# A change to a kernel

A Trainium2 kernel in raw Bass. Each change is traced through the code before it is run; then its result is given, and at the end why.

## The reference

~~~python
import numpy as np
import jax
import jax.numpy as jnp
def _softmax(x, axis=-1):
    return jax.nn.softmax(x, axis=axis)
def _gelu(x):
    return jax.nn.gelu(x, approximate=True)
def _silu(x):
    return jax.nn.silu(x)
def _sigmoid(x):
    return jax.nn.sigmoid(x)
def _layernorm(x, axis=-1, eps=1e-05):
    m = jnp.mean(x, axis=axis, keepdims=True)
    v = jnp.var(x, axis=axis, keepdims=True)
    return (x - m) / jnp.sqrt(v + eps)
def _scatter_add(tgt, idx, src, axis=0):
    return tgt.at[idx].add(src)
def _segment_sum(src, seg, n):
    return jax.ops.segment_sum(src, seg, n)
kernel_name = 'mk_xattn_seq_d1_seqx_r4_df9f0c'
def setup_inputs(seed: int=0):
    np.random.seed(seed)
    _w = jnp.asarray
    def _rec_inputs():
        import jax
        import jax.numpy as jnp
        _rk = jax.random.key(seed)
        x = -0.000296 + 1 * jax.random.normal(jax.random.fold_in(_rk, 1), (16, 256, 320), jnp.float32)
        _lenS = 256 - jax.random.randint(jax.random.fold_in(_rk, 7), (16,), 0, max(1, 256 // 4) + 1, jnp.int32)
        _lenS2 = 120 - jax.random.randint(jax.random.fold_in(_rk, 8), (16,), 0, max(1, 120 // 4) + 1, jnp.int32)
        _ctx_2048P = jax.random.normal(jax.random.fold_in(_rk, 11), (16, 16, 512), jnp.float32)
        _ctx_2048c = jax.random.dirichlet(jax.random.fold_in(_rk, 511), 0.3 * jnp.ones((16,), jnp.float32), (16, 120))
        _ctx_2048t = jnp.einsum('bsk,bkd->bsd', _ctx_2048c, _ctx_2048P)
        _ctx_2048t = _ctx_2048t * jax.lax.rsqrt(jnp.mean(jnp.square(_ctx_2048t)) + 1e-12) * 0.953939
        ctx_2048 = 0.00100794 + 0.99956 * (_ctx_2048t + 0.3 * jax.random.normal(jax.random.fold_in(_rk, 611), (16, 120, 512), jnp.float32))
        fside_S_0 = jax.random.uniform(jax.random.fold_in(_rk, 12), (256,), jnp.float32, 0.0, 0.999707)
        return (x, ctx_2048, fside_S_0)
    x, ctx_2048, fside_S_0 = _rec_inputs()
    def _L0_xattn_setup():
        import jax, jax.numpy as jnp
        import numpy as np
        import math
        HEADS = 20
        NUM_TOKENS = 4
        SEM_SCALE = 0.5
        IP_SCALE = 1.0
        TEXT_LEN = 77
        def _split_heads(x, B, H, D):
            return x.reshape(B, -1, H, D).transpose(0, 2, 1, 3)
        key = jax.random.key(seed)
        ks = jax.random.split(key, 10)
        B, S, C, CD = (4, 1024, 320, 512)
        def g(k, shape, std=1.0):
            return jax.random.normal(k, shape, dtype=jnp.float32) * std
        return {'hidden_states': g(ks[0], (B, S, C)), 'encoder_hidden_states': g(ks[1], (B, TEXT_LEN + NUM_TOKENS, CD)), 'spatial_mask': jax.random.uniform(ks[2], (S,), dtype=jnp.float32), 'Wq': g(ks[3], (C, C), 1.0 / math.sqrt(C)), 'Wk': g(ks[4], (CD, C), 1.0 / math.sqrt(CD)), 'Wv': g(ks[5], (CD, C), 1.0 / math.sqrt(CD)), 'Wk_ip': g(ks[6], (CD, C), 1.0 / math.sqrt(CD)), 'Wv_ip': g(ks[7], (CD, C), 1.0 / math.sqrt(CD)), 'Wout': g(ks[8], (C, C), 1.0 / math.sqrt(C)), 'bout': jnp.zeros((C,), dtype=jnp.float32)}
    _L0_xattn_all = _L0_xattn_setup()
    _L0_xattn_in = {k: v for k, v in _L0_xattn_all.items() if k in ('Wq', 'Wk', 'Wv', 'Wk_ip', 'Wv_ip', 'Wout', 'bout')}
    del _L0_xattn_all
    return {'x': x, 'ctx_2048': ctx_2048, 'fside_S_0': fside_S_0, 'L0_xattn_Wq': _L0_xattn_in['Wq'], 'L0_xattn_Wk': _L0_xattn_in['Wk'], 'L0_xattn_Wv': _L0_xattn_in['Wv'], 'L0_xattn_Wk_ip': _L0_xattn_in['Wk_ip'], 'L0_xattn_Wv_ip': _L0_xattn_in['Wv_ip'], 'L0_xattn_Wout': _L0_xattn_in['Wout'], 'L0_xattn_bout': _L0_xattn_in['bout']}
def reference(x, ctx_2048, fside_S_0, L0_xattn_Wq, L0_xattn_Wk, L0_xattn_Wv, L0_xattn_Wk_ip, L0_xattn_Wv_ip, L0_xattn_Wout, L0_xattn_bout):
    import jax
    import jax.numpy as jnp
    def _L0_xattn_ref(hidden_states, encoder_hidden_states, spatial_mask, Wq, Wk, Wv, Wk_ip, Wv_ip, Wout, bout):
        import jax, jax.numpy as jnp
        import numpy as np
        import math
        HEADS = 20
        NUM_TOKENS = 4
        SEM_SCALE = 0.5
        IP_SCALE = 1.0
        TEXT_LEN = 77
        def _split_heads(x, B, H, D):
            return x.reshape(B, -1, H, D).transpose(0, 2, 1, 3)
        B, S, C = hidden_states.shape
        D = C // HEADS
        scale = 1.0 / math.sqrt(D)
        residual = hidden_states
        text = encoder_hidden_states[:, :TEXT_LEN]
        ip = encoder_hidden_states[:, TEXT_LEN:]
        q = hidden_states @ Wq
        k_text = text @ Wk
        v_text = text @ Wv
        q_h = _split_heads(q, B, HEADS, D)
        k_h = _split_heads(k_text, B, HEADS, D)
        v_h = _split_heads(v_text, B, HEADS, D)
        logits = jnp.einsum('bhqd,bhkd->bhqk', q_h, k_h) * scale
        probs = jax.nn.softmax(logits, axis=-1)
        text_out = jnp.einsum('bhqk,bhkd->bhqd', probs, v_h)
        text_out = text_out.transpose(0, 2, 1, 3).reshape(B, S, C)
        ip_k = ip @ Wk_ip
        ip_v = ip @ Wv_ip
        ip_k_h = _split_heads(ip_k, B, HEADS, D)
        ip_v_h = _split_heads(ip_v, B, HEADS, D)
        scores = jnp.einsum('bhqd,bhkd->bhqk', q_h, ip_k_h) * scale
        text_probs = jax.nn.softmax(jnp.einsum('bqc,bkc->bqk', q, k_text) * scale, axis=-1)
        q_sem = jnp.einsum('bqk,bkc->bqc', text_probs, text)
        sem = jnp.einsum('bqc,bnc->bqn', q_sem, ip) * scale
        sem = jax.lax.stop_gradient(sem)
        fused = scores + SEM_SCALE * sem[:, None, :, :]
        ip_probs = jax.nn.softmax(fused, axis=-1)
        ip_probs = ip_probs * spatial_mask[None, None, :, None]
        ip_out = jnp.einsum('bhqk,bhkd->bhqd', ip_probs, ip_v_h)
        ip_out = ip_out.transpose(0, 2, 1, 3).reshape(B, S, C)
        hs = text_out + IP_SCALE * ip_out
        out = hs @ Wout + bout
        out = out + residual
        return out
    x = _L0_xattn_ref(x, ctx_2048, fside_S_0, L0_xattn_Wq, L0_xattn_Wk, L0_xattn_Wv, L0_xattn_Wk_ip, L0_xattn_Wv_ip, L0_xattn_Wout, L0_xattn_bout)
    return x
_drawn_inputs = setup_inputs
def setup_inputs(seed=0):
    import zlib
    import numpy as np
    out = dict(_drawn_inputs(seed))
    spreads = {'L0_xattn_bout': (0.0, 0.1)}
    factors = {}
    for name, (base, spread) in spreads.items():
        noise = np.random.default_rng([zlib.crc32(name.encode()), seed]).standard_normal(out[name].shape)
        drawn = base * np.exp(spread * noise) if base else spread * noise
        out[name] = jnp.asarray(drawn.astype(out[name].dtype))
    for name, factor in factors.items():
        out[name] = (out[name] * factor).astype(out[name].dtype)
    return out
~~~

## The kernel

This version passes the check below. Parts that the changes do not touch are left out, as marked.

~~~python
from contextlib import ExitStack
import concourse.bass as bass
from concourse import mybir
F32 = mybir.dt.float32
BF16 = mybir.dt.bfloat16
U16 = mybir.dt.uint16
ALU = mybir.AluOpType
ACT = mybir.ActivationFunctionType
AX_X = mybir.AxisListType.X
B, S, C, CD = 16, 256, 320, 512
H = 20
D = C // H
T, N = 77, 43
TOK = T + N
P = 128
PAIRS = B // 2
Q2 = 2 * S
TOK2 = 2 * TOK
KC = CD // P
CH = [(0, 8), (1, 8), (2, 4)]
ROWS = [D * nh for _, nh in CH]
TILES = Q2 // P
HG = 4
G = H // HG
# ... lines 25 to 28 left out
Q_PART = [0, 0, 0, 1, 1, 2]
K_PART = [0, 1, 2, 0, 1, 0]
SLOTS = len(Q_PART)
R_QK = SLOTS * D
R_SEM = R_QK
R_MAX = R_QK + 1
R_ALL = R_MAX + 6
SEG = 2 * D
VW = H * SEG
VG = [(G + 1) // 2, G // 2]
VH = [HG * SEG * n for n in VG]
# ... lines 40 to 53 stand in the diff
B_ID = 0
B_SELT = B_ID + P
B_SELQ = B_SELT + TOK
B_END = B_SELQ + HG * N
def xattn_kernel(nc, xT, xr, ctxT, fside, wq, wk, wkip, wv, wout, bout, cf, cb, krows, out):
    ctx = ExitStack()
    with ctx:
        def sb(name, shape, dt):
            return ctx.enter_context(nc.sbuf_tensor(name, shape, dt))
        def sem(name):
            return ctx.enter_context(nc.semaphore(name))
# ... lines 65 to 68 left out
        wout_sb = sb("wout_sb", [P, CHUNKS, C], F32)
        bias_sb = sb("bias_sb", [P, C], F32)
# ... lines 71 to 75 left out
        sel_t = cbs[:, B_SELT:B_SELT + TOK]
        sel_q = cbs[:, B_SELQ:B_END]
        weights_exps = sb("weights_exps", [P, 2 * KC * C], F32)
        wk_sb = weights_exps[:, 0:KC * C].rearrange("p (k n) -> p k n", k=KC)
# ... lines 80 to 86 stand in the diff
        hs = ctx_hs_ob[:, 0:CHUNKS * Q2].rearrange("p (g q) -> p g q", g=CHUNKS)
        ob = ctx_hs_ob[:, CHUNKS * Q2:CHUNKS * Q2 + TILES * C].rearrange("p (t n) -> p t n", t=TILES)
        rest = [sb(f"rest{i}", [P, Q2], F32) for i in range(2)]
        k_parts = sb("k_parts", [P, 3, 3, B * TOK], BF16)
        xT_sb = sb("xT_sb", [P, 3, Q2], F32)
        ctx_sb = sb("ctx_sb", [P, KC, TOK2], F32)
        xr_sb = sb("xr_sb", [P, TILES, C], F32)
        q_parts = sb("q_parts", [P, 3, 3, Q2], BF16)
        qpack = [sb(f"qpack{i}", [R_ALL, H, Q2], BF16) for i in range(2)]
        kpack = [sb(f"kpack{i}", [R_ALL, H, TOK2], BF16) for i in range(2)]
        v_sb = [[sb(f"v_sb{i}{u}", [TOK, 2, CHUNKS * HG, 32], F32) for u in range(2)] for i in range(2)]
        sempack = [sb(f"sempack{i}", [P, Q2], BF16) for i in range(2)]
        g_sb = [sb(f"g_sb{u}", [T, 3, N], F32) for u in range(2)]
        sem_low = sb("sem_low", [P, Q2], BF16)
        sem_hi = sb("sem_hi", [P, Q2], BF16)
        sem_mid = sem_hi
        sem_rest = sb("sem_rest", [P, Q2], F32)
        l_max = sb("l_max", [P, TILES], F32)
        l_den = sb("l_den", [P, TILES], F32)
        l_rec = sb("l_rec", [P, TILES], F32)
        l_exp = sb("l_exp", [P, TILES, T], F32)
        pT_sb = sb("pT_sb", [T, Q2], F32)
        m_neg = sb("m_neg", [P, 2, TILES * H], F32)
        z_sum = sb("z_sum", [P, 2, TILES * H], F32)
        z_ln = sb("z_ln", [P, 2, TILES * H], F32)
        m_rest = z_ln
# ... lines 113 to 126 stand in the diff
        l_mm, l_maxed, l_exped, l_normed = sem("l_mm"), sem("l_maxed"), sem("l_exped"), sem("l_normed")
        l_recip = sem("l_recip")
        pT_mm, pT_done, sem_mm = sem("pT_mm"), sem("pT_done"), sem("sem_mm")
        s_hi, s_rest, s_mid, s_pack, s_low = (sem(n) for n in ("s_hi", "s_rest", "s_mid", "s_pack", "s_low"))
        sq_mm, sq_max, sq_sub, sq_exp = sem("sq_mm"), sem("sq_max"), sem("sq_sub"), sem("sq_exp")
        sq_sum, sq_acc, ln_done = sem("sq_sum"), sem("sq_acc"), sem("ln_done")
        m_step, m_split, mT_mm, mT_done = sem("m_step"), sem("m_split"), sem("mT_mm"), sem("mT_done")
# ... lines 134 to 140 stand in the diff
                return
            eng.wait_ge(s, value)
        def run(eng, iteration):
# ... lines 144 to 153 left out
        def _(sp):
# ... lines 155 to 162 left out
            for i in range(2):
                sp.dma_start(kpack[i][R_SEM:R_ALL, :, :].bitcast(U16), krows).then_inc(d_const, 16)
            sp.dma_start(mask_raw[:], fside.rearrange("(a s) -> a s", a=1).broadcast_to((P, S))).then_inc(d_const, 16)
            sp.dma_start(bias_sb[:], bout.rearrange("(a s) -> a s", a=1).broadcast_to((P, C))).then_inc(d_const, 16)
# ... lines 167 to 169 left out
            sp.dma_start(wout_sb[:], wout.rearrange("g p n -> p g n")).then_inc(d_w, 16)
# ... lines 171 to 174 left out
            def iteration(j, q, old, cur, nxt):
                more = not isinstance(j, int) or j + 2 < PAIRS
                if not old and not cur:
                    sp.dma_start(xT_sb[:], xT[0].rearrange("c p q -> p c q")).then_inc(d_xT, 16)
                    sp.dma_start(ctx_sb[:], ctxT[0]).then_inc(d_ctx, 16)
                if nxt:
# ... lines 181 to 196 stand in the diff
                if cur:
                    need(sp, mT_done, j + 1)
                    sp.dma_start(qpack[q][R_MAX:R_ALL, :, :], mT_sb[:, :]).then_inc(d_mrow, 16)
                if nxt and more:
                    need(sp, v_mm, 4 * (j + 2))
                    sp.dma_start(ctx_sb[:], ctxT[j + 2]).then_inc(d_ctx, 16)
                if nxt:
                    need(sp, s_low, j + 2)
                    sp.dma_start(qpack[q ^ 1][R_SEM:R_SEM + 1, :, :],
                                 sem_low[2 * N - 1:2 * N, :].unsqueeze(1).broadcast_to((1, H, Q2))).then_inc(
                                     d_semrow, 16)
                if old:
                    need(sp, o_done, TILES * j)
                    sp.dma_start(out[j - 1], ob).then_inc(d_out, 16)
                if cur:
                    need(sp, o_done, TILES * j)
                    sp.dma_start(xr_sb[:], xr[j]).then_inc(d_xr, 16)
            run(sp, iteration)
            sp.wait_ge(d_out, 16 * PAIRS)
        @block.tensor
        def _(pe):
            def key_group(g, i):
                pe.wait_ge(d_ctx_g[i], 16 * (g // 2 + 1) if isinstance(g, int) else 8 * (g - i) + 16)
                for c, nh in CH:
# ... lines 221 to 226 left out
                    for w, t0, t1 in ((wk_sb, 0, T), (wkip_sb, T, TOK)):
                        for k in range(KC):
                            mm = pe.matmul(ps[:, :, :, t0:t1], w[:, k, P * c:P * c + nr], cg[:, :, k, :, t0:t1],
                                           start=(k == 0), stop=(k == KC - 1), skip_group_check=True)
                    mm.then_inc(k_mm, 1)
# ... lines 232 to 234 left out
            def queries(j, c):
                nr = ROWS[c]
                if c == 0:
                    pe.wait_ge(d_xT, 16 * (j + 2))
                    if not isinstance(j, int) or j >= 0:
# ... lines 240 to 246 stand in the diff
                    mm = pe.matmul(PJ[c % 2][0:nr, :], wq_sb[:, k, P * c:P * c + nr], xT_sb[:, k, :],
                                   start=(k == 0), stop=(k == 2))
                mm.then_inc(q_mm, 1)
            def values(j, u):
                if u == 0:
                    pe.wait_ge(d_ctx, 16 * (j + 2))
                    need(pe, q_rs, 3 * (j + 2))
                else:
                    need(pe, v_done, 4 * (j + 1) + 2)
                    need(pe, g_done, 2 * (j + 1) + 1)
                for half in range(2):
                    for k in range(KC):
                        lhs = ctx_sb[:, k, TOK * u:TOK * (u + 1)]
                        mm = pe.matmul(PJ[half][0:TOK, 0:VH[half]], lhs, wv_sb[:, k, VH[0] * half:VH[0] + VH[1] * half],
                                       start=(k == 0), stop=(k == KC - 1), skip_group_check=True)
                        if half == 1:
# ... lines 263 to 283 stand in the diff
            def semantic(j):
                need(pe, pT_done, j + 2)
                for u in range(2):
# ... lines 287 to 317 stand in the diff
                g, u = STEPS[n]
                if n == 0:
                    need(pe, d_mrow, 16 * j)
                    need(pe, d_semrow, 16 * j)
                for i in range(2):
                    need(pe, exped, N_ST * (j - 1) + 2 * n + i - 1)
                    pe.matmul(ST[i][0:TOK, :].rearrange("p (h q) -> p h q", h=2), sel_t,
                              sempack[q ^ 1][:, S * u:S * (u + 1)].unsqueeze(1).broadcast_to((P, 2, S)),
                              start=True, stop=False, skip_group_check=True)
                    for k in range(2):
                        h = HG * g + 2 * i + k
                        mm = pe.matmul(ST[i][0:TOK, S * k:S * (k + 1)], kpack[q ^ 1][:, h, TOK * u:TOK * (u + 1)],
                                       qpack[q ^ 1][:, h, S * u:S * (u + 1)],
                                       start=False, stop=(k == 1), skip_group_check=True)
                    mm.then_inc(st_mm, 1)
            def value_products(j, q, n):
                g, u = STEPS[n]
                c, e = divmod(g, 2)
                need(pe, masked, N_PV * (j - 1) + n + 1)
                if e == 0:
                    need(pe, hs_done, 2 * CHUNKS * (j - 1) + 2 * c + u)
                for i in range(HG):
                    mm = pe.matmul(NU[32 * i:32 * (i + 1), 0:S], v_sb[q ^ 1][u][:, e, HG * c + i, :], pt[n % 2][:, i, :],
                                   start=(e == 0), stop=(n in NUMS_AT), skip_group_check=True)
                mm.then_inc(pv_mm, 1)
            def project(j, t):
# ... lines 344 to 356 stand in the diff
            pe.wait_ge(d_w, 16 * (2 + KC))
            pe.wait_ge(k_rs, 3 * GROUPS)
            def iteration(j, q, old, cur, nxt):
                for n in range(N_PV):
# ... lines 361 to 385 stand in the diff
                if nxt:
                    text_probs_T(j)
                if old:
                    project(j, 2)
                if nxt:
                    semantic(j)
                if old:
                    project(j, 3)
# ... lines 394 to 399 stand in the diff
                    act.wait_ge(k_mm, n + 1)
                    act.activation(k_parts[0:nr, c, 0, GB * TOK * g:GB * TOK * (g + 1)], PJ[n % 2][0:nr, 0:GB * TOK],
                                   ACT.Copy).then_inc(k_hi, 1)
                    act.wait_ge(k_rs, n + 1)
                    act.activation(k_parts[0:nr, c, 1, GB * TOK * g:GB * TOK * (g + 1)], rest[n % 2][0:nr, 0:GB * TOK],
                                   ACT.Copy).then_inc(k_mid, 1)
            def q_high(j, c):
# ... lines 407 to 412 stand in the diff
                nr = ROWS[c]
                need(act, q_rs, 3 * (j + 1) + c + 1)
                act.activation(q_parts[0:nr, c, 1, :], rest[c % 2][0:nr, :], ACT.Copy).then_inc(q_mid, 1)
            def softmax_exp(j, n):
                if n >= 2:
                    need(act, pv_mm, N_PV * (j - 1) + n - 1)
                for i in range(2):
# ... lines 420 to 440 stand in the diff
                if n == NUMS_AT[0]:
                    need(act, o_mm, TILES * (j - 1))
                act.activation(hs[:, g // 2, S * u:S * (u + 1)], NU[:, 0:S], ACT.Copy).then_inc(hs_done, 1)
            def g_out(j, u):
                if u == 0:
                    need(act, sem_mm, j + 1)
                need(act, v_done, 4 * (j + 1) + 2 * u + 2)
                act.activation(g_sb[u][:], PJ[1][0:T, VH[1]:VH[1] + N].unsqueeze(1).broadcast_to((T, 3, N)), ACT.Copy,
                               scale=SCALE * SEM_SCALE).then_inc(g_done, 1)
            def iteration(j, q, old, cur, nxt):
# ... lines 451 to 489 stand in the diff
                    act.activation(pT_sb[:, :], PJ[1][0:T, :], ACT.Copy).then_inc(pT_done, 1)
                    need(act, sem_mm, j + 2)
                    need(act, s_pack, j + 1)
                    need(act, s_low, j + 1)
                    act.activation(sem_hi[:, :], PJ[0][:, :], ACT.Copy).then_inc(s_hi, 1)
                    need(act, s_rest, j + 2)
                    act.activation(sem_mid[:, :], sem_rest[:, :], ACT.Copy).then_inc(s_mid, 1)
            run(act, iteration)
        @block.vector
        def _(dve):
            dve.wait_ge(d_const, 16 * 6)
            dve.tensor_scalar(mask_sb[:, :], mask_raw[:, :], coef[:, 3:4], coef[:, 2:3], ALU.mult,
                              ALU.add).then_inc(mask_set, 1)
            for g in range(GROUPS):
                for c, nh in CH:
                    nr, n = D * nh, 3 * g + c
                    dve.wait_ge(k_hi, n + 1)
                    need(dve, k_low, n - 1)
# ... lines 508 to 544 stand in the diff
                need(dve, ln_done, j + 1)
                need(dve, mT_mm, j)
                dve.tensor_tensor(m_neg[:, :, :], m_neg[:, :, :], z_ln[:, :, :], ALU.subtract).then_inc(m_step, 1)
                need(dve, m_step, 4 * j + 1)
                dve.tensor_copy(m_parts[:, :, 0], by_tile(m_neg)).then_inc(m_step, 1)
                need(dve, m_step, 4 * j + 2)
                dve.tensor_tensor(by_tile(m_rest), by_tile(m_neg), m_parts[:, :, 0], ALU.subtract).then_inc(m_step, 1)
# ... lines 552 to 555 left out
            def q_remainder(j, c):
                nr = ROWS[c]
                need(dve, q_hi, 3 * (j + 1) + c + 1)
                need(dve, q_low, 3 * (j + 1) + c - 1)
                dve.scalar_tensor_tensor(rest[c % 2][0:nr, :], PJ[c % 2][0:nr, :], SCALE, q_parts[0:nr, c, 0, :],
                                         ALU.mult, ALU.subtract).then_inc(q_rs, 1)
            def values_out(j, q, u):
                for half in range(2):
                    v = v_sb[q ^ 1][u][:, half, 0:HG * VG[half], D * half:D * (half + 1)]
                    b = PJ[half][0:TOK, 0:VH[half]].rearrange("p (h k d) -> p h k d", k=2, d=D)
                    need(dve, v_mm, 4 * (j + 1) + 2 * u + half + 1)
                    dve.tensor_scalar(v, b[:, :, 0, :], coef[0:TOK, 2:3], None, ALU.mult).then_inc(v_half, 1)
                    need(dve, v_half, 4 * (j + 1) + 2 * u + half + 1)
                    dve.scalar_tensor_tensor(v, b[:, :, 1, :], coef[0:TOK, 3:4], v, ALU.mult,
                                             ALU.add).then_inc(v_done, 1)
            def output(j, t):
                if t == 0:
# ... lines 573 to 598 stand in the diff
                    dve.reciprocal(l_rec[:, :], l_den[:, :]).then_inc(l_recip, 1)
                    need(dve, l_recip, j + 2)
                    need(dve, pT_mm, j + 1)
                    dve.tensor_tensor(l_exp[:, :, :], l_exp[:, :, :],
                                      l_rec[:, :].unsqueeze(2).broadcast_to((P, TILES, T)), ALU.mult).then_inc(l_normed, 1)
                if old:
# ... lines 605 to 607 left out
                if nxt:
                    need(dve, s_hi, j + 2)
                    need(dve, s_pack, j + 1)
                    need(dve, s_low, j + 1)
                    dve.scalar_tensor_tensor(sem_rest[:, :], sem_hi[:, :], coef[:, 0:1], PJ[0][:, :], ALU.mult,
                                             ALU.add).then_inc(s_rest, 1)
                if nxt:
                    need(dve, s_mid, j + 2)
                    need(dve, s_rest, j + 2)
                    dve.scalar_tensor_tensor(sempack[q ^ 1][:, :], sem_mid[:, :], coef[:, 1:2], sem_rest[:, :],
                                             ALU.mult, ALU.add).then_inc(s_pack, 1)
# ... lines 619 to 624 left out
        def _(pool):
# ... lines 626 to 628 left out
            for g in range(GROUPS):
                for c, nh in CH:
                    nr, n = D * nh, 3 * g + c
# ... lines 632 to 637 left out
            def mask_probs(j, n):
                need(pool, exped, N_ST * (j - 1) + 2 * n + 2)
                pool.tensor_tensor(pt[n % 2][:, :, :], pt[n % 2][:, :, :],
                                   mask_sb[0:TOK, :].unsqueeze(1).broadcast_to((TOK, HG, S)), ALU.mult).then_inc(masked, 1)
            def iteration(j, q, old, cur, nxt):
# ... lines 643 to 650 stand in the diff
                                           ALU.subtract).then_inc(q_low, 1)
                if nxt:
# ... lines 653 to 663 stand in the diff
    f = np.zeros((P, C_END), np.float32)
    f[:, C_ID:C_ID + P] = np.eye(P)
    f[N:, C_COEF] = -1.0
    f[2 * N:, C_COEF + 1] = -1.0
    f[0:T, C_COEF + 2] = 1.0
    f[T:, C_COEF + 3] = 1.0
    b = np.zeros((P, B_END), np.float32)
    b[:, B_ID:B_ID + P] = np.eye(P)
    for r in range(P):
        b[r, B_SELT + T + r % N] = 1.0
        for i in range(HG):
# ... lines 675 to 717 left out
~~~

## The check

Each version is built for the chip and then run in the instruction-level simulator with its race detector on. The run must end, and the outputs must be finite and agree with the reference within bounds. A version can fail by a data race, a semaphore race, a deadlock, NaN or inf, wrong values, a read of memory that it has not written, or a refusal by the build. The simulator fills memory that was never written with NaN and refuses most reads of bytes that still belong to an earlier tile. The race detector takes semaphore waits and drains, with what follows from them, as order. Queue order serves between TensorE's matmuls and transposes, except in the row-tile case below; on another engine it does not order a compute instruction's write after an earlier compute instruction's read, whatever the distance. It also counts as data races, when nothing orders them, two engines on one PSUM bank and 32-partition quadrant, reads included; two matmuls from different row tiles of one tiling mode into one bank and quadrant; and two Pool instructions in which different Q7 cores both read or both write the same 16 partitions, the cores being counted from each operand's start partition. A wait on an engine's compute instruction covers its earlier compute instructions. Most reads of SBUF or PSUM bytes last written under another tensor's name are refused, padding included.

## Change 1, to the kernel above

~~~diff
--- before.py
+++ after.py
@@ -40,14 +40,13 @@
 CHUNKS = VG[0]
 STEPS = [(g, u) for c in range(CHUNKS) for u in range(2) for g in (2 * c, 2 * c + 1) if g < G]
 N_PV = len(STEPS)
-N_SQ = TILES * G
+UNITS = [(t, k) for t in range(TILES) for k in range(3)]
+N_SQ = len(UNITS)
+LAST_SUM = 2 * TILES
+QUERIES_AT = [1, 4, 7]
+LH = P
 N_ST = 2 * N_PV
 NUMS_AT = [n for n, (g, u) in enumerate(STEPS) if g % 2 or g == G - 1]
-ACC = G - 1
-def summed_by_act(m):
-    return m % G == ACC
-def subtracted(m):
-    return m + 1 - (m + 1) // G
 C_ID = 0
 C_COEF = C_ID + P
 C_END = C_COEF + 4
@@ -80,7 +79,7 @@
         wkip_sb = weights_exps[:, KC * C:2 * KC * C].rearrange("p (k n) -> p k n", k=KC)
         row_exps = [weights_exps[:, 2 * HG * TOK * i:2 * HG * TOK * (i + 1)].rearrange("p (h t) -> p h t", t=TOK)
                     for i in range(2)]
-        acc_exps = weights_exps[:, 4 * HG * TOK:5 * HG * TOK]
+        acc_exps = weights_exps[:, 4 * HG * TOK:5 * HG * TOK].rearrange("p (h t) -> p h t", t=TOK)
         ctx_hs_ob = sb("ctx_hs_ob", [P, 4 * KC * TOK2], F32)
         ctx_g = [ctx_hs_ob[:, 2 * KC * TOK2 * i:2 * KC * TOK2 * (i + 1)].rearrange("p (g k t) -> p g k t", g=2, k=KC)
                  for i in range(2)]
@@ -113,14 +112,18 @@
         m_parts = sb("m_parts", [P, TILES, 3, 2, H], BF16)
         mT_sb = sb("mT_sb", [6 * H, Q2], BF16)
         pt = [sb(f"pt{i}", [TOK, HG, S], F32) for i in range(2)]
-        bank = [ctx.enter_context(nc.psum_tensor(f"bank{i}", [P, 512], F32)) for i in range(8)]
-        PJ = bank[0:2]
-        SQ = bank[2:5]
-        ST = bank[5:7]
-        NU = bank[7]
+        def bank(name, banks=1):
+            return ctx.enter_context(nc.psum_tensor(name, [P, 512 * banks], F32))
+        PJ = [bank(f"PJ{i}") for i in range(2)]
+        SQ2 = bank("SQ2", 2)
+        SQ = [SQ2[:, 512 * i:512 * (i + 1)] for i in range(2)]
+        LG = bank("LG")
+        ST = [bank(f"ST{i}") for i in range(2)]
+        NU = bank("NU")
         d_const, d_wk, d_w, d_ctx_g = sem("d_const"), sem("d_wk"), sem("d_w"), [sem("d_ctx_g0"), sem("d_ctx_g1")]
         d_xT, d_ctx, d_xr = sem("d_xT"), sem("d_ctx"), sem("d_xr")
-        d_pack, d_mrow, d_semrow, d_out = sem("d_pack"), sem("d_mrow"), sem("d_semrow"), sem("d_out")
+        d_pack, d_pack_last = sem("d_pack"), sem("d_pack_last")
+        d_mrow, d_semrow, d_out = sem("d_mrow"), sem("d_semrow"), sem("d_out")
         k_mm, k_hi, k_rs, k_mid, k_low = (sem(n) for n in ("k_mm", "k_hi", "k_rs", "k_mid", "k_low"))
         q_mm, q_hi, q_rs, q_mid, q_low = (sem(n) for n in ("q_mm", "q_hi", "q_rs", "q_mid", "q_low"))
         v_mm, v_done, g_done = sem("v_mm"), sem("v_done"), sem("g_done")
@@ -134,7 +137,8 @@
         st_mm, exped, masked, pv_mm, hs_done = sem("st_mm"), sem("exped"), sem("masked"), sem("pv_mm"), sem("hs_done")
         o_mm, o_done, xb_done = sem("o_mm"), sem("o_done"), sem("xb_done")
         mask_set, v_zero, v_half = sem("mask_set"), sem("v_zero"), sem("v_half")
-        D_PACK = 16 * 2 * 3 * SLOTS
+        D_PACK = 16 * 2 * 2 * SLOTS
+        D_LAST = 16 * 2 * SLOTS
         block = ctx.enter_context(nc.Block())
         def need(eng, s, value):
             if isinstance(value, int) and value <= 0:
@@ -181,16 +185,17 @@
                     if not old and not cur:
                         sp.wait_ge(k_low, 3 * GROUPS)
                     for c, nh in CH:
+                        packed = d_pack_last if c == 2 else d_pack
                         if old:
                             sp.wait_ge(st_mm, N_ST * (j - 1) + min(8 * (c + 1), N_ST))
                         for s in range(SLOTS):
                             sp.dma_start(kpack[q ^ 1][D * s:D * (s + 1), 8 * c:8 * c + nh, :],
                                          k_parts[0:D * nh, c, K_PART[s], bass.ds(TOK2 * (j + 1), TOK2)]).then_inc(
-                                             d_pack, 16)
+                                             packed, 16)
                         need(sp, q_low, 3 * (j + 1) + c + 1)
                         for s in range(SLOTS):
                             sp.dma_start(qpack[q ^ 1][D * s:D * (s + 1), 8 * c:8 * c + nh, :],
-                                         q_parts[0:D * nh, c, Q_PART[s], :]).then_inc(d_pack, 16)
+                                         q_parts[0:D * nh, c, Q_PART[s], :]).then_inc(packed, 16)
                 if nxt and more:
                     need(sp, q_mm, 3 * (j + 2))
                     sp.dma_start(xT_sb[:], xT[j + 2].rearrange("c p q -> p c q")).then_inc(d_xT, 16)
@@ -240,7 +245,6 @@
                         pe.wait_ge(s_rest, j + 1)
                 if c == 1 and (not isinstance(j, int) or j >= 0):
                     need(pe, pT_done, j + 1)
-                    need(pe, mT_done, j)
                 if c == 2:
                     need(pe, q_rs, 3 * (j + 1) + 1)
                 for k in range(3):
@@ -263,21 +267,25 @@
                             mm = pe.matmul(PJ[1][0:TOK, VH[1]:VH[1] + N], lhs, ctx_sb[:, k, TOK * u + T:TOK * (u + 1)],
                                            start=False, stop=(k == KC - 1), skip_group_check=True)
                     mm.then_inc(v_mm, 1)
-            def text_logits(j, q):
-                pe.wait_ge(d_pack, D_PACK * (j + 2))
-                need(pe, v_done, 4 * (j + 2) - 1)
+            def text_logits(j, q, h0, h1):
+                if h0 == 0:
+                    pe.wait_ge(d_pack, D_PACK * (j + 2))
+                    if not isinstance(j, int) or j >= 0:
+                        need(pe, sq_acc, TILES * (j + 1))
+                        need(pe, l_exped, TILES * (j + 1))
+                else:
+                    pe.wait_ge(d_pack_last, D_LAST * (j + 2))
                 for t in range(TILES):
-                    for h in range(H):
-                        mm = pe.matmul(PJ[0][:, T * t:T * (t + 1)], qpack[q ^ 1][0:R_QK, h, P * t:P * (t + 1)],
+                    for h in range(h0, h1):
+                        mm = pe.matmul(LG[:, T * t:T * (t + 1)], qpack[q ^ 1][0:R_QK, h, P * t:P * (t + 1)],
                                        kpack[q ^ 1][0:R_QK, h, TOK * (t // 2):TOK * (t // 2) + T],
                                        start=(h == 0), stop=(h == H - 1), skip_group_check=True)
-                mm.then_inc(l_mm, 1)
+                if h1 == H:
+                    mm.then_inc(l_mm, 1)
             def text_probs_T(j):
                 need(pe, l_normed, j + 2)
                 need(pe, g_done, 2 * (j + 2))
                 need(pe, v_done, 4 * (j + 2))
-                if not isinstance(j, int) or j >= 0:
-                    need(pe, mT_done, j + 1)
                 for t in range(TILES):
                     mm = pe.transpose(PJ[1][0:T, P * t:P * (t + 1)], l_exp[:, t, :], ident)
                 mm.then_inc(pT_mm, 1)
@@ -287,31 +295,32 @@
                     mm = pe.matmul(PJ[0][:, S * u:S * (u + 1)], g_sb[u][:].rearrange("p r n -> p (r n)")[:, 0:P],
                                    pT_sb[:, S * u:S * (u + 1)], start=True, stop=True, skip_group_check=True)
                 mm.then_inc(sem_mm, 1)
-            def logits_read(j, m):
-                if summed_by_act(m):
-                    need(pe, sq_acc, TILES * j + m // G + 1)
+            def rows(j, q, r):
+                t, k = UNITS[r]
+                if r == 0:
+                    need(pe, s_pack, j + 1)
+                    need(pe, o_done, TILES * (j - 1))
+                if k < 2:
+                    need(pe, sq_sub, LAST_SUM * j + 2 * t + k)
+                elif t == 0:
+                    need(pe, l_exped, TILES * (j + 1))
                 else:
-                    need(pe, sq_sub, subtracted(N_SQ - 1) * j + subtracted(m))
-            def rows(j, q, n):
-                t, g = divmod(n, G)
-                b = SQ[n % 3]
-                if n == 0:
-                    need(pe, s_pack, j + 1)
-                if n < 3:
-                    need(pe, o_done, TILES * (j - 1))
-                else:
-                    logits_read(j, n - 3)
-                for i in range(HG):
-                    pe.matmul(b[:, TOK * i:TOK * (i + 1)], qpack[q][0:R_QK, HG * g + i, P * t:P * (t + 1)],
-                              kpack[q][0:R_QK, HG * g + i, TOK * (t // 2):TOK * (t // 2 + 1)],
-                              start=(i == 0), stop=False, skip_group_check=True)
-                ip = b[:, 0:HG * TOK].rearrange("p (h t) -> p h t", h=HG)[:, :, T:TOK]
-                pe.matmul(ip, sempack[q][:, P * t:P * (t + 1)], sel_q.rearrange("p (h n) -> p h n", h=HG),
-                          start=False, stop=True, skip_group_check=True).then_inc(sq_mm, 1)
+                    need(pe, sq_acc, TILES * j + t)
+                for g in (2 * k, 2 * k + 1) if k < 2 else (G - 1,):
+                    b = SQ[g % 2] if k < 2 else LG
+                    for i in range(HG):
+                        pe.matmul(b[:, LH * i:LH * i + TOK], qpack[q][0:R_QK, HG * g + i, P * t:P * (t + 1)],
+                                  kpack[q][0:R_QK, HG * g + i, TOK * (t // 2):TOK * (t // 2 + 1)],
+                                  start=(i == 0), stop=False, skip_group_check=True)
+                    ip = b[:, :].rearrange("p (h t) -> p h t", t=LH)[:, :, T:TOK]
+                    mm = pe.matmul(ip, sempack[q][:, P * t:P * (t + 1)], sel_q.rearrange("p (h n) -> p h n", h=HG),
+                                   start=False, stop=True, skip_group_check=True)
+                mm.then_inc(sq_mm, 1)
             def maxima_T(j):
                 need(pe, m_split, j + 1)
+                need(pe, exped, N_ST * j)
                 for t in range(TILES):
-                    mm = pe.transpose(PJ[1].bitcast(BF16)[0:6 * H, P * t:P * (t + 1)],
+                    mm = pe.transpose(ST[0].bitcast(BF16)[0:6 * H, P * t:P * (t + 1)],
                                       m_parts[:, t].rearrange("p a k h -> p (a k h)"), ident_b)
                 mm.then_inc(mT_mm, 1)
             def columns(j, q, n):
@@ -344,13 +353,12 @@
                 if t == 0:
                     need(pe, hs_done, 2 * CHUNKS * j)
                     if not isinstance(j, int) or j < PAIRS:
-                        logits_read(j, N_SQ - 2)
-                        logits_read(j, N_SQ - 1)
+                        need(pe, sq_sub, LAST_SUM * (j + 1))
                     need(pe, o_done, TILES * (j - 1))
-                if t >= 3:
-                    need(pe, o_done, TILES * (j - 1) + t - 2)
+                if t >= 2:
+                    need(pe, o_done, TILES * (j - 1) + t - 1)
                 for c in range(CHUNKS):
-                    mm = pe.matmul(SQ[t % 3][:, 0:C], hs[:, c, P * t:P * (t + 1)], wout_sb[:, c, :],
+                    mm = pe.matmul(SQ[t % 2][:, 0:C], hs[:, c, P * t:P * (t + 1)], wout_sb[:, c, :],
                                    start=(c == 0), stop=(c == CHUNKS - 1))
                 mm.then_inc(o_mm, 1)
             pe.wait_ge(d_const, 16 * 6)
@@ -361,25 +369,24 @@
                     if old:
                         columns(j, q, n)
                     if cur:
-                        rows(j, q, 2 * n)
-                        rows(j, q, 2 * n + 1)
+                        rows(j, q, n)
                     if old and n:
                         value_products(j, q, n - 1)
-                    if nxt and n in (1, 4, 7):
-                        queries(j, n // 3)
+                    if nxt and n in QUERIES_AT:
+                        queries(j, QUERIES_AT.index(n))
+                if cur:
+                    for r in range(N_PV, N_SQ):
+                        rows(j, q, r)
                 if old:
                     value_products(j, q, N_PV - 1)
                 if nxt:
                     values(j, 0)
-                if cur:
-                    if nxt:
-                        need(pe, g_done, 2 * (j + 1) + 1)
+                    text_logits(j, q, 0, 2 * 8)
+                    values(j, 1)
+                if cur:
                     maxima_T(j)
                 if nxt:
-                    if cur:
-                        need(pe, mT_done, j + 1)
-                    values(j, 1)
-                    text_logits(j, q)
+                    text_logits(j, q, 2 * 8, H)
                 if old:
                     project(j, 0)
                     project(j, 1)
@@ -394,6 +401,7 @@
             run(pe, iteration)
         @block.scalar
         def _(act):
+            act.preload_act_table_set("natural_log_exp_and_others")
             for g in range(GROUPS):
                 for c, nh in CH:
                     nr, n = D * nh, 3 * g + c
@@ -407,6 +415,7 @@
                 nr = ROWS[c]
                 if c == 0:
                     need(act, d_pack, D_PACK * (j + 1))
+                    need(act, d_pack_last, D_LAST * (j + 1))
                 need(act, q_mm, 3 * (j + 1) + c + 1)
                 act.activation(q_parts[0:nr, c, 0, :], PJ[c % 2][0:nr, :], ACT.Copy, scale=SCALE).then_inc(q_hi, 1)
             def q_middle(j, c):
@@ -420,21 +429,21 @@
                     need(act, st_mm, N_ST * (j - 1) + 2 * n + i + 1)
                     act.activation(pt[n % 2][:, 2 * i:2 * i + 2, :].rearrange("p h q -> p (h q)"), ST[i][0:TOK, :],
                                    ACT.Exp).then_inc(exped, 1)
-            def row_exp(j, n):
-                for m in (2 * n, 2 * n + 1):
-                    if not summed_by_act(m):
-                        e = row_exps[n % 2][:, HG * (m % 2):HG * (m % 2 + 1), :]
-                        need(act, sq_sub, subtracted(N_SQ - 1) * j + subtracted(m))
-                        act.activation(e, e, ACT.Exp).then_inc(sq_exp, 1)
-            def row_exp_sum(j, m):
-                need(act, sq_max, N_SQ * j + m + 1)
-                need(act, sq_acc, TILES * j + m // G)
-                for i in range(HG):
-                    for kind, t0, t1 in ((0, 0, T), (1, T, TOK)):
-                        at = HG * m + i
-                        done = act.activation(acc_exps[:, TOK * i + t0:TOK * i + t1], SQ[m % 3][:, TOK * i + t0:TOK * i + t1], ACT.Exp,
-                                              bias=m_neg[:, kind, at:at + 1], accum_out=z_sum[:, kind, at:at + 1])
-                done.then_inc(sq_acc, 1)
+            def row_exp(j, r):
+                t, k = UNITS[r]
+                if k < 2:
+                    need(act, sq_sub, LAST_SUM * j + 2 * t + k + 1)
+                    act.activation(row_exps[k][:, :, :], row_exps[k][:, :, :], ACT.Exp).then_inc(sq_exp, 1)
+                else:
+                    need(act, sq_max, N_SQ * j + r + 1)
+                    need(act, sq_acc, TILES * j + t)
+                    for i in range(HG):
+                        for kind, t0, t1 in ((0, 0, T), (1, T, TOK)):
+                            at = H * t + HG * (G - 1) + i
+                            done = act.activation(acc_exps[:, i, t0:t1], LG[:, LH * i + t0:LH * i + t1], ACT.Exp,
+                                                  bias=m_neg[:, kind, at:at + 1],
+                                                  accum_out=z_sum[:, kind, at:at + 1])
+                    done.then_inc(sq_acc, 1)
             def products_out(j, n):
                 g, u = STEPS[n]
                 need(act, pv_mm, N_PV * (j - 1) + n + 1)
@@ -451,39 +460,39 @@
                 for n in range(N_PV):
                     if old:
                         softmax_exp(j, n)
-                    if cur and n:
-                        row_exp(j, n - 1)
-                    if cur and summed_by_act(2 * n):
-                        row_exp_sum(j, 2 * n)
-                    if cur and summed_by_act(2 * n + 1):
-                        row_exp_sum(j, 2 * n + 1)
                     if old and n - 1 in NUMS_AT:
                         products_out(j, n - 1)
-                    if nxt and n in (1, 4, 7):
-                        q_high(j, n // 3)
-                    if nxt and n in (2, 5, 8):
-                        q_middle(j, n // 3)
-                if cur:
-                    row_exp(j, N_PV - 1)
+                    if cur and n and UNITS[n - 1][1] < 2:
+                        row_exp(j, n - 1)
+                    if cur and UNITS[n][1] == 2:
+                        row_exp(j, n)
+                    if nxt and n in QUERIES_AT:
+                        q_high(j, QUERIES_AT.index(n))
+                    if nxt and n - 1 in QUERIES_AT:
+                        q_middle(j, QUERIES_AT.index(n - 1))
+                if cur:
+                    for r in range(N_PV - 1, N_SQ):
+                        row_exp(j, r)
                 if old:
                     products_out(j, N_PV - 1)
-                if cur:
-                    need(act, sq_sum, N_PV * (j + 1))
+                if nxt:
+                    g_out(j, 0)
+                if cur:
+                    need(act, sq_sum, LAST_SUM * (j + 1))
                     need(act, sq_acc, TILES * (j + 1))
                     need(act, m_split, j)
                     act.activation(z_ln[:, :, :], z_sum[:, :, :], ACT.Ln).then_inc(ln_done, 1)
                 if nxt:
-                    g_out(j, 0)
+                    g_out(j, 1)
                 if cur:
                     need(act, mT_mm, j + 1)
                     need(act, d_mrow, 16 * j)
-                    act.activation(mT_sb[:, :], PJ[1].bitcast(BF16)[0:6 * H, 0:Q2], ACT.Copy).then_inc(mT_done, 1)
-                if nxt:
-                    g_out(j, 1)
+                    act.activation(mT_sb[:, :], ST[0].bitcast(BF16)[0:6 * H, 0:Q2], ACT.Copy).then_inc(mT_done, 1)
+                if nxt:
                     need(act, l_maxed, j + 2)
                     need(act, l_normed, j + 1)
                     for t in range(TILES):
-                        act.activation(l_exp[:, t, :], PJ[0][:, T * t:T * (t + 1)], ACT.Exp, bias=l_max[:, t:t + 1],
+                        act.activation(l_exp[:, t, :], LG[:, T * t:T * (t + 1)], ACT.Exp, bias=l_max[:, t:t + 1],
                                        accum_out=l_den[:, t:t + 1]).then_inc(l_exped, 1)
                     need(act, pT_mm, j + 2)
                     need(act, sem_mm, j + 1)
@@ -508,37 +517,40 @@
                     dve.tensor_tensor(rest[n % 2][0:nr, 0:GB * TOK], PJ[n % 2][0:nr, 0:GB * TOK],
                                       k_parts[0:nr, c, 0, GB * TOK * g:GB * TOK * (g + 1)],
                                       ALU.subtract).then_inc(k_rs, 1)
-            def row_max(j, m):
-                need(dve, sq_mm, N_SQ * j + m + 1)
-                if m == 0:
+            def heads(r):
+                t, k = UNITS[r]
+                return slice(H * t + 2 * HG * k, H * t + min(2 * HG * (k + 1), H))
+            def unit_logits(r):
+                return (SQ2 if UNITS[r][1] < 2 else LG)[:, :].rearrange("p (h t) -> p h t", t=LH)
+            def row_max(j, r):
+                need(dve, sq_mm, N_SQ * j + r + 1)
+                if r == 0:
                     need(dve, m_split, j)
-                b = SQ[m % 3][:, 0:HG * TOK].rearrange("p (h t) -> p h t", h=HG)
-                dve.tensor_reduce(m_neg[:, 0, HG * m:HG * (m + 1)], b[:, :, 0:T], AX_X, ALU.max, negate=True)
-                dve.tensor_reduce(m_neg[:, 1, HG * m:HG * (m + 1)], b[:, :, T:TOK], AX_X, ALU.max,
+                b = unit_logits(r)
+                dve.tensor_reduce(m_neg[:, 0, heads(r)], b[:, :, 0:T], AX_X, ALU.max, negate=True)
+                dve.tensor_reduce(m_neg[:, 1, heads(r)], b[:, :, T:TOK], AX_X, ALU.max,
                                   negate=True).then_inc(sq_max, 1)
-            def subtract_max(j, n):
-                for m in (2 * n, 2 * n + 1):
-                    if summed_by_act(m):
-                        continue
-                    need(dve, sq_max, N_SQ * j + m + 1)
-                    if n >= 2:
-                        need(dve, sq_sum, N_PV * j + n - 1)
-                    b = SQ[m % 3][:, 0:HG * TOK].rearrange("p (h t) -> p h t", h=HG)
-                    e = row_exps[n % 2][:, HG * (m % 2):HG * (m % 2 + 1), :]
-                    for kind, t0, t1 in ((0, 0, T), (1, T, TOK)):
-                        done = dve.tensor_tensor(e[:, :, t0:t1], b[:, :, t0:t1],
-                                                 m_neg[:, kind, HG * m:HG * (m + 1)].unsqueeze(2).broadcast_to(
-                                                     (P, HG, t1 - t0)), ALU.add)
-                    done.then_inc(sq_sub, 1)
-            def row_sum(j, n):
-                chunks = [m for m in (2 * n, 2 * n + 1) if not summed_by_act(m)]
-                need(dve, sq_exp, subtracted(N_SQ - 1) * j + subtracted(chunks[-1]))
-                if n == 0:
+            def subtract_max(j, r):
+                t, k = UNITS[r]
+                if k == 2:
+                    return
+                need(dve, sq_max, N_SQ * j + r + 1)
+                if t:
+                    need(dve, sq_sum, LAST_SUM * j + 2 * t + k - 1)
+                for kind, t0, t1 in ((0, 0, T), (1, T, TOK)):
+                    done = dve.tensor_tensor(row_exps[k][:, :, t0:t1], unit_logits(r)[:, :, t0:t1],
+                                             m_neg[:, kind, heads(r)].unsqueeze(2).broadcast_to(
+                                                 (P, 2 * HG, t1 - t0)), ALU.add)
+                done.then_inc(sq_sub, 1)
+            def row_sum(j, r):
+                t, k = UNITS[r]
+                if k == 2:
+                    return
+                need(dve, sq_exp, LAST_SUM * j + 2 * t + k + 1)
+                if r == 0:
                     need(dve, ln_done, j)
-                lo, hi = chunks[0], chunks[-1] + 1
-                e = row_exps[n % 2][:, HG * (lo - 2 * n):HG * (hi - 2 * n), :]
-                dve.tensor_reduce(z_sum[:, 0, HG * lo:HG * hi], e[:, :, 0:T], AX_X, ALU.add)
-                dve.tensor_reduce(z_sum[:, 1, HG * lo:HG * hi], e[:, :, T:TOK], AX_X, ALU.add).then_inc(sq_sum, 1)
+                dve.tensor_reduce(z_sum[:, 0, heads(r)], row_exps[k][:, :, 0:T], AX_X, ALU.add)
+                dve.tensor_reduce(z_sum[:, 1, heads(r)], row_exps[k][:, :, T:TOK], AX_X, ALU.add).then_inc(sq_sum, 1)
             def split_maxima(j):
                 def by_tile(a):
                     return a[:, :, :].rearrange("p k (t h) -> p t k h", t=TILES)
@@ -573,26 +585,29 @@
                     need(dve, d_out, 16 * (j - 1))
                     need(dve, xb_done, j)
                 need(dve, o_mm, TILES * (j - 1) + t + 1)
-                dve.tensor_tensor(ob[:, t, :], SQ[t % 3][:, 0:C], xr_sb[:, t, :], ALU.add).then_inc(o_done, 1)
+                dve.tensor_tensor(ob[:, t, :], SQ[t % 2][:, 0:C], xr_sb[:, t, :], ALU.add).then_inc(o_done, 1)
             def iteration(j, q, old, cur, nxt):
                 for n in range(N_PV):
                     if cur:
-                        row_max(j, 2 * n)
-                        row_max(j, 2 * n + 1)
+                        row_max(j, n)
                         subtract_max(j, n)
                         if n:
                             row_sum(j, n - 1)
-                    if nxt and n in (1, 4, 7):
-                        q_remainder(j, n // 3)
-                if cur:
-                    row_sum(j, N_PV - 1)
+                    if nxt and n in QUERIES_AT:
+                        q_remainder(j, QUERIES_AT.index(n))
+                if cur:
+                    for r in range(N_PV, N_SQ):
+                        row_max(j, r)
+                        subtract_max(j, r)
+                        row_sum(j, r - 1)
+                if nxt:
+                    values_out(j, q, 0)
+                if cur:
                     split_maxima(j)
-                if nxt:
-                    values_out(j, q, 0)
                 if nxt:
                     values_out(j, q, 1)
                     need(dve, l_mm, j + 2)
-                    dve.tensor_reduce(l_max[:, :], PJ[0][:, 0:TILES * T].rearrange("p (t k) -> p t k", t=TILES), AX_X,
+                    dve.tensor_reduce(l_max[:, :], LG[:, 0:TILES * T].rearrange("p (t k) -> p t k", t=TILES), AX_X,
                                       ALU.max, negate=True).then_inc(l_maxed, 1)
                 if nxt:
                     need(dve, l_exped, TILES * (j + 2))
@@ -643,8 +658,13 @@
                 for n in range(N_PV):
                     if old:
                         mask_probs(j, n)
-                    if nxt and n in (2, 5, 8):
-                        c = n // 3
+                    if old and n == 4:
+                        need(pool, d_xr, 16 * j)
+                        pool.tensor_tensor(xr_sb[:, :, :], xr_sb[:, :, :],
+                                           bias_sb[:, :].unsqueeze(1).broadcast_to((P, TILES, C)),
+                                           ALU.add).then_inc(xb_done, 1)
+                    if nxt and n - 1 in QUERIES_AT:
+                        c = QUERIES_AT.index(n - 1)
                         nr = ROWS[c]
                         need(pool, q_mid, 3 * (j + 1) + c + 1)
                         pool.tensor_tensor(q_parts[0:nr, c, 2, :], rest[c % 2][0:nr, :], q_parts[0:nr, c, 1, :],
@@ -653,11 +673,6 @@
                     need(pool, s_mid, j + 2)
                     need(pool, d_semrow, 16 * (j + 1))
                     pool.tensor_tensor(sem_low[:, :], sem_rest[:, :], sem_mid[:, :], ALU.subtract).then_inc(s_low, 1)
-                if cur:
-                    need(pool, d_xr, 16 * (j + 1))
-                    pool.tensor_tensor(xr_sb[:, :, :], xr_sb[:, :, :],
-                                       bias_sb[:, :].unsqueeze(1).broadcast_to((P, TILES, C)),
-                                       ALU.add).then_inc(xb_done, 1)
             run(pool, iteration)
 def constants():
     import numpy as np
~~~

### Trace

1. Hunks in order.
- Constants: `UNITS` (12 pairs), `N_SQ` = 12, `LAST_SUM` = 8, `QUERIES_AT`, `LH` = 128; the `subtracted` helpers go.
- `acc_exps` becomes 3-D.
- PSUM is renamed: PJ 2 banks, SQ2 2, LG 1, ST 2, NU 1.
- `d_pack` is split off into `d_pack_last`, with `D_PACK` = 384 and `D_LAST` = 192.
- SP: chunk 2 increments the new semaphore.
- PE: `queries` loses a `mT_done` wait. `text_logits` moves to LG in two calls. `rows` goes by units. `maxima_T` moves to ST[0]. `project` uses two banks. The issue order changes.
- ACT: table preload, `row_exp` by unit, later `mT_sb` copy, LG reads.
- DVE: reductions over 8 heads, LG maxima.
- Pool: the bias add moves to `old and n == 4`.

2. Constants. G = 5, TILES = 4, CHUNKS = 3, `STEPS` has 10 entries, N_ST = 20. Units r = 3t + k, of which 8 have k < 2. PSUM takes 2+2+1+2+1 = 8 banks, which is exactly the 16 KiB per partition. `acc_exps` ends at 5·4·120 = 2400 of 2560 columns.

3. Pack counts. Each chunk sends 6 + 6 DMAs. Chunks 0 and 1 give 24·16 = 384 = `D_PACK`; chunk 2 gives 12·16 = 192 = `D_LAST`. In iteration -1 the waits are 384 and 192, in iteration 0 they are 768 and 384. Heads 0 to 15 belong to chunks 0 and 1, so `text_logits(j, q, 0, 2 * 8)` reads landed bytes, and the second call waits for `d_pack_last`. `q_high` waits on both semaphores before rewriting `q_parts`.

4. SQ2 in `rows`. Unit r with k < 2 waits for `sq_sub` >= 8j + 2t + k. Unit 0 waits 8j, unit 1 waits 8j+1, unit 3 waits 8j+2, unit 10 waits 8j+7: always the preceding SQ2 unit's subtraction, behind whose wait the DVE maximum also lies. Projection reads are covered by `need(pe, o_done, TILES * (j - 1))` at r = 0. Within a bank `start=(i == 0)` comes once, the next three heads find clear bits and overwrite, and the `ip` matmul adds. Columns 120 to 127 of each head are never written, but the views take 0:T and T:TOK only.

5. LG turnover. Unit 2 waits `l_exped` >= 4(j+1), reached by iteration j-1; units 5, 8 and 11 wait `sq_acc` >= 4j+1, 4j+2, 4j+3. That increment follows the ACT wait on `sq_max`, so the DVE read is finished too. `text_logits` waits `sq_acc` 4(j+1) before reusing the bank. No access here is unordered.

6. Accumulation in LG. The first call runs
`for t in range(TILES): for h in range(h0, h1)` with `start=(h == 0)` and h from 0 to 15; the second runs h from 16 to 19, where `start` is always False. All four tiles share the single bank LG, at columns 0:77, 77:154, 154:231 and 231:308, and each matmul writes 128 partitions. Does tile 0's partial sum survive between the calls? The Trainium skill's PSUM page states that a `first_mm` matmul clears the written bits over the whole 2 KiB bank on every quadrant written, leaving the data, and that a matmul without it overwrites where the bit is clear.
- t = 0, h = 0 clears the bank; h = 1..15 add on columns 0:77.
- t = 1, h = 0 has start=True: bits of 0:77 are cleared too. t = 2 and t = 3 do likewise.
- After the first call only columns 231:308 have their bits set.
- Second call, t = 0, h = 16: start=False on clear bits, so it overwrites the 16-head sum; h = 17..19 add. The same happens for t = 1 and t = 2.

Tiles 0 to 2 thus hold the sum over heads 16 to 19 only; tile 3 is whole. Before the change each tile went through all 20 heads before the next tile's start, so the clear hurt nothing. `skip_group_check=True` asks for the groups not to be checked. Between the calls `values(j, 1)` and `maxima_T` write PJ and ST, so nothing restores the bits.

7. Does it reach the output? `l_max`, `l_exp` and `l_normed` use LG directly, then `pT_sb`, `semantic`, `sempack`, and the IP columns of `rows` and `columns`. Instead of 320 channels the text softmax sees 64 for three of four tiles, in every pair. The semantic term is a 512-channel dot product scaled by 0.125, of order one or more, added to the IP logits; `ip_out` then changes over three quarters of the rows. Values remain finite, since the maximum is taken from the same numbers.

8. Does something fail earlier? ST[0] in `maxima_T`: `need(pe, exped, N_ST * j)` covers the old exponentials, and `columns` at n = 0 of the next iteration waits `d_mrow` 16(j+1), which follows `mT_done`. The removed `mT_done` waits protected PJ[1], which the transposes no longer use.

9. Deadlock at the tail. PE: values(0), logits 0..15, values(1), `maxima_T`, logits 16..19. DVE: values_out(0), `split_maxima`, values_out(1), `l_max`. ACT: g_out(0), Ln, g_out(1), `mT_sb`, l_exp. values(1) wants g_out(0); `split_maxima` wants Ln; g_out(1) wants values_out(1), which wants values(1); `maxima_T` wants `m_split`. SP issues every pack before waiting on `mT_done`. The chain has no cycle.

10. Unit loops. ACT handles k = 2 at n and k < 2 at n+1, then r = 9, 10, 11: each once. DVE sums r = 0..8 in the loop and 9, 10 after it, so `sq_sum` reaches 8. `row_exps[k]` at t > 0 waits for `sq_sum` 8j+2t+k-1, the previous sum of that buffer; across pairs `ln_done` orders it, because Ln waited for all sums.

11. Bias add. At iteration j it waits `d_xr` 16j, the load of `xr[j-1]`, and `output` waits `xb_done` j. Counts match from j = 1 to 8. `preload_act_table_set` has no definition among the printed lines; nothing rests on it here.

12. Weighing. Ordering and counts close at every place traced. The split accumulation in LG is certain on every schedule, from the first pair on, and raises no error by itself. The forecast is finite but wrong outputs, found on comparison with the reference.

Verdict before the run: it gives wrong values (chance of passing: 4 in 100).

### Result

The version gave wrong values.

~~~text
output 0 (16, 256, 320): relative error 4.579e-01 (under 2e-2 is asked for); farthest at (15, 37, 176): -3.3974175453186035 for 3.546462297439575
~~~

## Trying a fix

Step 6 found it: the error 4.579e-01, against a bound of 2e-2, fits tiles 0 to 2 of `LG` losing heads 0 to 15. A repair can keep every tile's written bits between the calls, with `start` only on the bank's first matmul.

~~~diff
--- before.py
+++ after.py
@@ -280,5 +280,5 @@
                         mm = pe.matmul(LG[:, T * t:T * (t + 1)], qpack[q ^ 1][0:R_QK, h, P * t:P * (t + 1)],
                                        kpack[q ^ 1][0:R_QK, h, TOK * (t // 2):TOK * (t // 2) + T],
-                                       start=(h == 0), stop=(h == H - 1), skip_group_check=True)
+                                       start=(t == 0 and h == 0), stop=(h == H - 1), skip_group_check=True)
                 if h1 == H:
                     mm.then_inc(l_mm, 1)
~~~

Tile 0's head 0 clears the whole bank. Head 0 of tiles 1 to 3 then meets clear bits on its own 77 columns and overwrites stale data; heads 1 to 19 add, across both calls. `rows` relies on the same rule in `LG`. No semaphore count or space changes. The remaining risk is a second numerical fault behind the first, or a slip in left-out lines; neither shows in the printed code. Chance of passing: 92 in 100.

The patched version passed the check.

The pass confirms that one clear per `text_logits` sequence is enough in the simulator; the patched version was not run on a chip. The patch cures the fault: the bits of all four tiles now outlive the break between the calls. It adds no wait and gives up nothing of the change, keeping both calls and `LG`. The check shows no other printed place that needs mending, and no other hunk of the change is proven alone. The placing of `start` is not the only possible repair: running all 20 heads of a tile in one call, as the kernel did before the change, would also keep the sums, but it would take back the split.

## Why change 1 failed

Step 6 names the rule that decides the case, from the Trainium skill's PSUM page: a matmul with `first_mm` clears the written bits of the whole 2 KiB bank on the quadrants it writes. A chip would be harmed too: the page gives wrong numbers without an error, as measured on trn2.

The trace in hindsight. The forecast was right, and step 6 decided it; step 7 carried the loss to the output. Step 4's "never written" holds for `rows` alone: `project` writes columns 0:320 of the same two banks, and the views leave columns 120 to 127 out anyway. The patched version alters only the start flag and passes, so the findings on order, deadlock and counts in steps 3 to 5 and 8 to 11 are borne out for the simulator, `preload_act_table_set` included. Step 7's size of the semantic term is an estimate, supported only by the large error. Step 7 also errs in naming `l_normed` among the direct users of `LG`: it is a semaphore, and the multiplication that increments it reads `l_exp` and `l_rec`, so the loss reaches it only through the exponentials. No second fault showed.

To carry over. When accumulations over several regions share one PSUM bank, whether they are split into passes or interleaved, check that no region's `start=True` comes between another region's first and last matmul in that bank and quadrant.
